# A change to a kernel

A Trainium2 kernel in raw Bass. Each change is traced through the code before it is run; then its result is given, and at the end why.

## The inputs

From the reference program:

~~~python
kernel_name = 'mk_decoder_postln_d2_seqx_r4_85ebd2'
~~~

The reference program's inputs, by name, type and shape:

~~~text
x: float32 [2, 512, 256]
ctx_1024: float32 [2, 1024, 256]
mask_1x1xSxS2_fk0: float32 [1, 1, 512, 1024]
mask_BxS2_bk0: bool [2, 1024]
L0_attn_W_qkv: float32 [256, 768]
L0_attn_b_qkv: float32 [768]
L0_attn_W_out: float32 [256, 256]
L0_attn_b_out: float32 [256]
L0_xattn_Wq: float32 [256, 256]
L0_xattn_Wk: float32 [256, 256]
L0_xattn_Wv: float32 [256, 256]
L0_xattn_Wo: float32 [256, 256]
L0_ffn_w_gate: float32 [768, 256]
L0_ffn_w_up: float32 [768, 256]
L0_ffn_w_down: float32 [256, 768]
L1_attn_W_qkv: float32 [256, 768]
L1_attn_u_qkv: float32 [768]
L1_attn_sigma_qkv: float32 [1]
L1_attn_W_proj: float32 [256, 256]
L1_attn_u_proj: float32 [256]
L1_attn_sigma_proj: float32 [1]
L1_xattn_wq: float32 [256, 256]
L1_xattn_wk: float32 [256, 256]
L1_xattn_wv: float32 [256, 256]
L1_ffn_Wr: float32 [256, 8]
L1_ffn_br: float32 [8]
L1_ffn_W1: float32 [8, 256, 256]
L1_ffn_b1: float32 [8, 256]
L1_ffn_W2: float32 [8, 256, 256]
L1_ffn_b2: float32 [8, 256]
~~~

## The kernel

This version passes the check below. Parts that the changes do not touch are left out, as marked.

~~~python
from contextlib import ExitStack
import concourse.bass as bass
from concourse import mybir
ALU = mybir.AluOpType
ACT = mybir.ActivationFunctionType
AX = mybir.AxisListType.X
F32 = mybir.dt.float32
BF16 = mybir.dt.bfloat16
U8 = mybir.dt.uint8
U32 = mybir.dt.uint32
I16 = mybir.dt.int16
U16 = mybir.dt.uint16
P = 128
B, S, S2, D = 2, 512, 1024, 256
T = B * S
C2 = B * S2
NT = T // P
NC = C2 // P
KC = D // P
H, HD = 16, 16
FI = 768
FC = FI // P
# ... lines 23 to 25 left out
QT = S // P
# ... lines 27 to 35 left out
INPUTS = ["x", "xT", "ctxT", "attn_mask", "key_pad", "L0_Wqkv", "L0_bqkv", "L0_Wout", "L0_bout",
          "WqT", "WkT", "WvT", "WoT", "w_gate", "w_up", "w_down",
          "L1_Wqkv", "L1_u_qkv", "L1_sigma_qkv", "L1_Wproj", "L1_u_proj", "L1_sigma_proj",
# ... lines 39 to 42 left out
def build(nc, t, out):
    ctx = ExitStack()
    with ctx:
# ... lines 46 to 53 left out
        ones = sb("ones", [P, P])
# ... lines 55 to 81 left out
        psum = ctx.enter_context(nc.psum_tensor("psum", [P, 8 * 512], F32))
        ps = [psum[:, 512 * i:512 * i + 512] for i in range(8)]
# ... lines 84 to 88 left out
        maskn = [[R2[:, 4096 + 1024 * q:5120 + 1024 * q] for q in range(QT)],
# ... lines 90 to 113 left out
        maskraw = R4[:, 0:4096].rearrange("p (t n) -> p t n", t=QT)
        vs1 = R4[:, 0:2048].rearrange("p (t n) -> p t n", t=NT)
        padv = [R1[:, 7168:8192], wq0[:].rearrange("p c s n -> p (c s n)")]
        R3u, R3w = R3[:, 0:1024], R3[:, 1024:3072]
        xwkT = cs[:, 0, 0:512].rearrange("p (c n) -> p c n", c=KC)
        xwv = cs[:, 0, 512:1024].rearrange("p (c n) -> p c n", c=KC)
        xwqT = cs[:, 1, 0:512].rearrange("p (c n) -> p c n", c=KC)
# ... lines 121 to 131 left out
        diag = work[1][:, 0:P]
# ... lines 133 to 139 left out
        loaded = {n: sem("ld_" + n) for n in (
            "stage_a", "stage_b", "ctx", "qk0", "ropes", "consts", "ffn", "l1", "moe", "moe2", "misc", "masks", "xw", "xctx", "moe_w")}
# ... lines 142 to 145 left out
        def sg(name):
            if name not in S_:
                S_[name] = sem(name)
            return S_[name]
# ... lines 150 to 168 left out
        def chain(eng, s, count):
            def link(ins):
                count[0] += 1
                ins.then_inc(s, 1)
                eng.wait_ge(s, count[0])
            return link
        def wait(eng, s, v):
            if not isinstance(v, int) or v > 0:
                eng.wait_ge(s, v)
        def since(eng, p, name, v):
            if not isinstance(v, int) or v > 0 or p["prev"]:
                wait(eng, sg(name), v + p["base"][name])
        def of_rows(eng, name, key, v):
            if v > 0:
                eng.wait_ge(sg(name), NT * "013".index(key) + v)
        def of_norm(eng, name, k, v):
            if v > 0:
                eng.wait_ge(sg(name), NT * k + v)
# ... lines 187 to 197 left out
        def product_a(eng, qkv, h0, h1):
            q, k, v = thirds(qkv)
            n = h1 - h0
            return eng.tensor_tensor(prodA.rearrange("p (h g d) -> p h g d", h=H, g=H)[:, h0:h1],
                                     q[:, h0:h1].unsqueeze(2).broadcast_to([P, n, H, HD]),
                                     k.unsqueeze(1).broadcast_to([P, n, H, HD]), ALU.mult)
        def product_b(eng, qkv, h0, h1):
            q, k, v = thirds(qkv)
            n = h1 - h0
            return eng.tensor_tensor(prodB.rearrange("p (g h d) -> p g h d", g=H, h=H)[:, :, h0:h1],
                                     esc.rearrange("p (h g) -> p g h", h=H)[:, :, h0:h1].unsqueeze(3)
                                     .broadcast_to([P, H, n, HD]),
                                     v.unsqueeze(2).broadcast_to([P, H, n, HD]), ALU.mult)
# ... lines 211 to 217 left out
        def over_pairs(eng, body, p, unrolled=False):
# ... lines 219 to 223 left out
            with eng.Fori(1, H // 2 - 1) as i:
# ... lines 225 to 227 left out
        col = lambda ap, n: ap.unsqueeze(2).broadcast_to([*ap.shape, n])
        def wnat(w):
            a = (R4[:, 0:1536], downT[:].rearrange("p c n -> p (c n)"),
                 qks.rearrange("p a b -> p (a b)").bitcast(F32))[w]
            return a.rearrange("p (r n) -> p r n", r=FC if w < 2 else KC)
# ... lines 233 to 243 left out
        rows = R1[:, NT * ROW:2 * NT * ROW].rearrange("p (e n) -> p e n", e=NE)
        plain = R1[:, 4352:6400].rearrange("p (t n) -> p t n", t=NT)
        fin = R4[:, 0:2048].rearrange("p (e n) -> p e n", e=NE)
        gated = R3[:, 2048:4096].rearrange("p (e n) -> p e n", e=NE)
        w1s = R2[:, 4096:8192].rearrange("p (e c n) -> p e c n", e=NE, c=KC)
        w2s = R2[:, 0:4096].rearrange("p (e c n) -> p e c n", e=NE, c=KC)
        ein = R3[:, 0:2048].rearrange("p (c n) -> p c n", c=KC)
        ones_b, upper_b = keyok[:, 0:P], keyok[:, P:2 * P]
        ohot_b = keyok[:, 2 * P:2 * P + NT * NE]
        hT = wqkv0[:, 0, 0:512].rearrange("p (s f n) -> p s f n", s=2, f=KC)
        b1s = sb("b1s", [P, NE, KC])
        brow = sb("brow", [P, NE])
        wr = sb("wr", [P, KC, NE])
        scol = sb("scol", [P, NE])
        eid = sb("eid", [P, NE])
        slot_to, token = sb("slot_to", [P, NT], U32), sb("token", [P, NE], U32)
        lg, sub, ex, tmp = [sb(f"route{n}", [P, NT, NE]) for n in range(4)]
        nlmax, esum, first, pos, slot = [sb(f"rs{n}", [P, NT, 1]) for n in range(5)]
        blank = sb("blank", [P, ROW])
        mv_e, row_var, row_rstd = sb("mv_e", [P, NE, 2]), sb("row_var", [P, NE]), sb("row_rstd", [P, NE])
# ... lines 264 to 279 stand in the diff
            of_rows(act, "aT_ready", key, i + 1)
            wait(act, sg("y" + key), i - 1)
            copy(attT[:, i % 2, :, :], ps[(0 if i < QT else 4) + i % 2][:, 0:2 * P].rearrange("p (c n) -> p c n", c=KC))\
                .then_inc(sg("aT_copied"), 1)
        def turned_att(act, copy, i, key):
            of_rows(act, "aT_ready", key, i + 1)
            wait(act, sg("y" + key), i - 1)
            copy(attT[:, i % 2, :, :], ps[7][:, 0:2 * P].rearrange("p (c n) -> p c n", c=KC))\
                .then_inc(sg("aT_copied"), 1)
        def kpart(n):
            return small_parts[n % 2]
        def qpart(n, base=6):
            if base < 6:
                a = R1[:, 4096 + 768 * n:]
            else:
                a = R3[:, 768 * n:] if n < 4 else R1[:, (0, 4096)[n // 2 % 2] + 2048 + 768 * (n % 2):]
            a = a[:, 0:768]
            return a.bitcast(BF16).rearrange("p (a n) -> p a n", a=3)
        def chunk1(n):
# ... lines 299 to 334 left out
        def _(sp):
            def load(dst, src, name):
                sp.dma_start(dst, src).then_inc(loaded[name], 16)
# ... lines 338 to 340 left out
            load(first_bias, t["L0_bqkv"].unsqueeze(0), "stage_a")
# ... lines 342 to 346 left out
            sp.wait_ge(loaded["stage_b"], 16)
# ... lines 348 to 358 left out
            load(padbytes, t["key_pad"].unsqueeze(0).broadcast_to([P, C2]), "ropes")
# ... lines 360 to 363 left out
            def store(st, stored, dst, parts, m, c):
                for r0, nr, a0, step in runs(parts):
                    src = st[:, a0:a0 + nr, :] if step else st[:, a0:a0 + 1, :].broadcast_to([P, nr, 512])
                    sp.dma_start(dst[r0:r0 + nr, m * P:m * P + P, c * 512:c * 512 + 512].rearrange("a p n -> p a n"),
                                 src).then_inc(stored, 16)
            def store_late(n):
                first, last = late_first[n], late_last[n].unsqueeze(1)
                if n < 2:
                    for r0, nr, src in ((0, 3, first[:, 0:1, :].broadcast_to([P, 3, 512])),
                                        (3, 2, first[:, 1:2, :].broadcast_to([P, 2, 512])), (5, 1, last)):
# ... lines 374 to 380 left out
            def swap(n, key, pair, done):
                sp.wait_ge(sg(key + "_copied"), n + 1)
# ... lines 383 to 398 left out
            load(maskraw, t["attn_mask"].rearrange("(t p) n -> p t n", p=P), "masks")
# ... lines 400 to 405 left out
            first_heads(sp, passes[0], q0_parts, k0_parts)
            sp.wait_ge(sg("y0"), NT)
            for n in range(4):
                swap(4 + n, "k0", (late_k[n], late_k_swapped[n]), "k0_swapped")
            for n in range(2, 4):
                swap(n, "q0", raw_q[n], f"q0_swapped{n}")
            for i in range(1, H // 2):
                head(sp, passes[0], q0_parts, k0_parts, i, 0)
                head(sp, passes[0], q0_parts, k0_parts, i, 1)
                if i >= 2:
                    sp.wait_ge(sg("part_last"), 6 + i - 2 + 1)
                    store_late(i - 2)
            sp.wait_ge(batch_stored[1], 48 * 2)
            sp.wait_ge(part_stored[1], 48 * 2 + 64 * 4)
            first_heads(sp, passes[1], q0_parts, k0_parts)
            load(wnat(1), t["w_gate"].rearrange("(r p) n -> p r n", p=P), "ffn")
            sp.wait_ge(sg("mask"), 3)
            load(wnat(0), t["w_up"].rearrange("(r p) n -> p r n", p=P), "ffn")
            load(wqkv1[:], kcv(t["L1_Wqkv"]), "l1")
# ... lines 425 to 437 stand in the diff
            load(w1s, t["W1"].rearrange("e (c p) n -> p e c n", p=P), "moe_w")
            sp.wait_ge(sg("y_ffn"), NT)
            for k in range(2):
                load(b2s[k], t["b2"][4 * k:4 * k + 4].unsqueeze(0).broadcast_to([P, 4, D]), "moe")
            load(wr[:], t["Wr"].rearrange("(c p) n -> p c n", p=P), "moe")
            load(brow[:], t["br"].unsqueeze(0).broadcast_to([P, NE]), "moe")
            load(b1s[:], t["b1"], "moe")
            load(scol[:], t["slot_cols"], "moe2")
            load(eid[:], t["expert_ids"].unsqueeze(0).broadcast_to([P, NE]), "moe2")
            for n in range(8):
                w, m, c = chunk1(n)
                sp.wait_ge(sg("part_last"), 12 + n + 1)
                store(qpart(n), batch_stored[c], (q1_parts, k1_parts)[w], (PART_Q, PART_K)[w], m, c)
                if n == 4:
                    sp.wait_ge(batch_stored[0], 48 * 6)
                    first_heads(sp, passes[2], q1_parts, k1_parts)
            other_heads(sp, passes[2], q1_parts, k1_parts)
            sp.wait_ge(batch_stored[1], 48 * 6)
            first_heads(sp, passes[3], q1_parts, k1_parts)
            other_heads(sp, passes[3], q1_parts, k1_parts)
            sp.wait_ge(sg("blank"), 1)
            sp.dma_start(slot_in.rearrange("(e p) n -> p e n", p=P), blank[:].unsqueeze(1).broadcast_to([P, NE, ROW]))\
# ... lines 460 to 474 left out
        def _(pe):
            def mm(o, l, r, a, z):
                return pe.matmul(o, l, r, start=a, stop=z, skip_group_check=True)
            def busy(n, bank):
                for _ in range(n):
                    mm(ps[bank][:, 0:P], ones[:], ones[:], True, True)
            pe.wait_ge(sg("consts_on_chip"), 1)
            busy(12, 7)
            pe.wait_ge(loaded["stage_a"], 80)
            def qkv(i):
                wait(pe, sg("qkv_copied"), i)
                if i == 1:
                    pe.wait_ge(loaded["stage_b"], 64)
                for n in range(2):
                    o = ps[n][:, 0:384]
                    for c in range(KC):
                        mm(o, xT[:, c, i * P:i * P + P], wqkv0[:, c, n * 384:n * 384 + 384], c == 0, False)
                    b = slice(n * 384, n * 384 + 384)
                    if i == 0:
                        m = mm(o, ones[0:1, :], first_bias[:, b], False, True)
                    else:
                        m = mm(o, ones_rows, bias_rows[:, b], False, True)
                m.then_inc(sg("qkv_ready"), 1)
            def context_k(i):
                if i == 0:
                    pe.wait_ge(loaded["ctx"], 48)
                m_, n_ = i % KC, i // KC
                wait(pe, sg("k0_copied"), i - 1)
                for c in range(KC):
                    m = mm(ps[2 + i % 2][:], wkk[:, c, m_ * P:m_ * P + P], ctxT[:, c, n_ * 512:n_ * 512 + 512],
                           c == 0, c == KC - 1)
                m.then_inc(sg("k0_ready"), 1)
            def context_v(i):
                for s in range(2):
                    tile = 2 * i + s
                    wait(pe, sg("v0_copied"), tile - 1)
                    for c in range(KC):
                        m = mm(ps[4 + s][:, 0:D], ctxT[:, c, tile * P:tile * P + P], wvv[:, c, :],
# ... lines 513 to 520 left out
            def mixed_projected(i):
                of_rows(pe, "aT_copied", "0", i + 1)
                wait(pe, sg("added0"), i)
                for c in range(KC):
                    mm(ps[6][:, 0:D], attT[:, i % 2, c, :], wout0[:, c, :], c == 0, False)
                mm(ps[6][:, 0:D], ones_rows, bias_rows[:, 3 * D:4 * D], False, True).then_inc(sg("y0"), 1)
            def turn_att(i, key):
                of_rows(pe, "aT_copied", key, i - 1)
                for c in range(KC):
                    m = pe.transpose(ps[(0 if i < QT else 4) + i % 2][:, c * P:c * P + P],
                                     att[:, i, c * P:c * P + P], ident[:])
                m.then_inc(sg("aT_ready"), 1)
            def project_att(i, w, key):
                of_rows(pe, "aT_copied", key, i + 1)
                wait(pe, sg("added" + key), i - 1)
                for c in range(KC):
                    m = mm(ps[(2 if i < QT else 6) + i % 2][:, 0:D], attT[:, i % 2, c, :], w[:, c, :], c == 0, c == KC - 1)
                m.then_inc(sg("y" + key), 1)
            def project_second(w, key):
                turn_att(QT, key)
                for i in range(QT, NT):
# ... lines 542 to 547 stand in the diff
                for g in range(H):
                    m = mm(ps[6][:, 256:512], ident[:], prodB[:, g * D:g * D + D], g == 0, g == H - 1)
                m.then_inc(sg("mix_sum"), 1)
            def first_rows_turned():
                for g in range(2):
                    of_norm(pe, "normed", 0, 2 * g + 2)
                    of_norm(pe, "xT_copied", 0, 2 * g)
                    for k in range(4):
                        m = pe.transpose(ps[2][:, k * P:k * P + P],
                                         X[:, 2 * g + k // 2, k % 2 * P:k % 2 * P + P], ident[:])
                    m.then_inc(sg("xT_turned"), 2)
            def q0_projected(n):
                m_, c_ = n % KC, n // KC
                wait(pe, sg("q0_copied"), n - 1)
                for c in range(KC):
                    m = mm(ps[2 + n % 2][:], wq0[:, c, 0, m_ * P:m_ * P + P], xT[:, c, c_ * 512:c_ * 512 + 512],
                           c == 0, c == KC - 1)
                m.then_inc(sg("q0_ready"), 1)
            qkv(0)
            for i in range(NT):
                if i == 1:
                    pe.wait_ge(loaded["misc"], 48)
                if i >= 1:
                    mix_sum(i - 1)
                if i + 1 < NT:
                    qkv(i + 1)
                else:
                    pe.wait_ge(loaded["qk0"], 32)
                    pe.wait_ge(sg("k0_copied"), 4)
                    of_norm(pe, "xT_copied", 0, QT)
                    q0_projected(0)
                    q0_projected(1)
                if i >= 1:
                    mixed_turned(i - 1)
                if i % 2 == 0:
                    context_k(i // 2)
                if i >= 1:
                    mixed_projected(i - 1)
                if i == 6:
# ... lines 587 to 592 stand in the diff
            pe.wait_ge(sg("q0_copied"), 2)
            for n in range(4, 8):
                context_k(n)
            def weights_transposed(n, weights):
                for w, rows, cols in weights:
                    pe.wait_ge(sg("dequantised"), w + 1)
                    wn = wnat(w)
                    blocks = [(r, c) for c in range(cols) for r in range(rows)]
                    for g in range(0, 12, 4):
                        wait(pe, sg("wT_copied"), n - 1)
                        for k, (r, c) in enumerate(blocks[g:g + 4]):
                            m = pe.transpose(ps[n % 2][:, k * P:k * P + P], wn[:, r, c * P:c * P + P], ident[:])
                        m.then_inc(sg("wT_ready"), 1)
                        n += 1
                pe.wait_ge(sg("wT_copied"), n)
            def ln_transposes(k, first=0, last=NT, bank=0):
                for i in range(first, last):
                    of_norm(pe, "normed", k, i + 1)
                    of_norm(pe, "xT_copied", k, i - 1)
# ... lines 612 to 614 left out
            def spectral(w):
# ... lines 616 to 618 left out
                for a in range(0, n, P):
                    for c in range(KC):
                        m = mm(ps[7][:, at + a // P:at + a // P + 1], wt[:, c, a:a + P],
                               small[:, 8 + 2 * w + c:9 + 2 * w + c], c == 0, c == KC - 1)
                m.then_inc(sg("sn_ready"), 1)
            pe.wait_ge(sg("qkv_copied"), NT)
            ln_transposes(0, QT, NT)
            of_norm(pe, "xT_copied", 0, NT)
# ... lines 627 to 630 left out
            def attend(p):
                if not p["prev"]:
                    wait(pe, sg("pass"), passes.index(p))
                def score(p, i, j):
# ... lines 635 to 641 left out
                    for a in range(0, w, 512):
                        e = min(w, a + 512)
                        bank = 2 * (j % 2) + a // 512 if p["full"] else j % 4
                        m = mm(ps[bank][:, 0:e - a],
# ... lines 646 to 659 left out
                def values(p, i, s, half):
# ... lines 661 to 664 left out
                    if not p["full"]:
                        for n, (g, k, q0, q1) in enumerate(CAUSAL_SHARES):
                            m = mm(ps[6][32 * g:32 * g + 32, q0:q1], vst[:, s, k, :], pT[s][:, k, q0:q1], n < 4,
                                   g % 2 == 0 or n >= 4)
                    for g in range(4) if p["full"] else ():
                        k = 4 * half + g
                        m = mm(ps[6][32 * g:32 * g + 32, :], vst[:, s, k, :], pT[s][:, k, :], half == 0, k >= p["kb"] - 4)
# ... lines 672 to 681 left out
                def first_rows(step):
                    key, w = ("1", wo0) if p["full"] else ("3", wproj1)
# ... lines 684 to 686 left out
                    if step < QT:
                        turn_att(step, key)
                    if step == 1:
                        since(pe, p, "maxed", 8 * H // 2)
                    if step > 0:
                        project_att(step - 1, w, key)
# ... lines 693 to 719 left out
                        values(p, H // 2 - 1, 1, half)
                    first_rows(3)
                    back(p, H // 2 - 1, 1)
                    first_rows(4)
                    since(pe, p, "summed", H)
            attend(passes[0])
            attend(passes[1])
            def ahead_bank(n):
                wait(pe, sg("ahead_copied"), n - 3)
                return ps[2 + n % 4]
            def ahead_key(n, b, g):
                o, m_, h = ahead_bank(n), g % KC, g // KC
                for c in range(KC):
                    m = mm(o[:], xwkq[:, c, m_ * P:m_ * P + P], xctxT[b][:, c, h * 512:h * 512 + 512], c == 0, c == KC - 1)
                m.then_inc(sg("ahead_ready"), 1)
            def ahead_value(n, g):
                o = ahead_bank(n)
                for k in range(2):
                    for c in range(KC):
# ... lines 739 to 756 stand in the diff
                if n < 2:
                    pe.wait_ge(sg("xq_ready"), h + 1)
                if n == 2:
                    pe.wait_ge(sg("ahead_copied"), 1)
                for c in range(KC):
# ... lines 762 to 772 stand in the diff
                gate_up(n)
            spectral(0)
            spectral(1)
            pe.wait_ge(sg("xproj_copied"), KC)
            pe.wait_ge(loaded["xctx"], 32)
            pe.wait_ge(sg("gu_copied"), 4 * FC)
            for g in range(3):
                ahead_key(1 + g, 1, g)
            amax_spread(2)
            weights_transposed(6, ((2, KC, FC),))
            ahead_value(4, 2)
            amax_spread(3)
            ahead_key(5, 1, 3)
            for g in range(3, 6):
                ahead_value(3 + g, g)
            pe.wait_ge(sg("sn_squared"), 1)
            mm(ps[7][:, 16:28], ones[:], small[:, 28:40], True, True).then_inc(sg("sn_summed"), 1)
            for g in range(4):
                ahead_key(9 + g, 0, g)
            for g in range(6, 8):
# ... lines 793 to 795 left out
            amax_spread(4)
            busy(10, 2)
            for i in range(NT):
                pe.wait_ge(sg("hq_ready"), i + 1)
                wait(pe, sg("added_ffn"), i - 1)
                for f in range(FC):
                    m = mm(ps[4 + i % 2][:, 0:D], ffn_u[:, f, i * P:i * P + P], downT[:, f, :], f == 0, f == FC - 1)
                m.then_inc(sg("y_ffn"), 1)
            pe.wait_ge(sg("w1_scaled"), 1)
            for n in range(8):
                w_, m_, c_ = chunk1(n)
                if n % 4 == 0:
                    ln_transposes(2, QT * c_, QT * c_ + QT)
                    of_norm(pe, "xT_copied", 2, QT * c_ + QT)
                f0 = w_ * D + m_ * P
                wait(pe, sg("qk1_copied"), n - 1)
                for c in range(KC):
                    m = mm(ps[2 + n % 2][:], wqkv1[:, c, f0:f0 + P], xT[:, c, c_ * 512:c_ * 512 + 512],
# ... lines 814 to 817 left out
                for i in range(2 * n - 8, 2 * n - 6) if n >= 4 else ():
                    wait(pe, sg("v1_copied"), i - 1)
                    for c in range(KC):
                        m = mm(ps[4 + i % 2][:, 0:D], xT[:, c, i * P:i * P + P], wqkv1[:, c, 2 * D:3 * D],
# ... lines 822 to 825 left out
            pe.wait_ge(loaded["consts"], 32)
            for g, q0, q1 in ((0, 320, 512), (1, 0, 320), (2, 0, 128), (2, 448, 512), (3, 0, 256)):
                mm(ps[6][32 * g:32 * g + 32, q0:q1], ones[:, 0:32], causal[:, 0:q1 - q0], True, True)
# ... lines 829 to 832 left out
            def x_score(i):
                wait(pe, sg("x_exped"), i - 1)
                for n in range(2):
                    for c in range(KC):
                        m = mm(ps[2 * (i % 2) + n][:], xT[:, c, i * P:i * P + P],
                               xkey[i // QT][:, c, n * 512:n * 512 + 512], c == 0, c == KC - 1)
                m.then_inc(sg("x_scored"), 1)
            def x_turn(i):
                pe.wait_ge(sg("x_exped"), i + 1)
                for half in range(2):
                    wait(pe, sg("x_pT%d" % half), i)
# ... lines 844 to 847 left out
            def x_out(i):
                wait(pe, sg("added4"), i - 1)
                for k in range(8):
# ... lines 851 to 853 left out
                    m = mm(ps[6 + i % 2][:, 0:D], xpT[:, i % 2, k, :], xval[n // 2][:, n % 2 * D:n % 2 * D + D],
# ... lines 855 to 857 left out
            of_norm(pe, "xT_copied", 3, QT)
            x_score(0)
            ln_transposes(3, QT, NT, 4)
            of_norm(pe, "xT_copied", 3, NT)
# ... lines 862 to 868 left out
            pe.wait_ge(loaded["moe"], 16 * 5)
            for h in range(2):
                for i in range(QT * h, QT * h + QT):
                    of_norm(pe, "normed", 4, i + 1)
# ... lines 873 to 875 left out
                for i in range(QT * h, QT * h + QT):
                    of_norm(pe, "xT_copied", 4, i + 1)
                    for c in range(KC):
                        m = mm(ps[4][:, i * NE:i * NE + NE], xT[:, c, i * P:i * P + P], wr[:, c, :], c == 0, c == KC - 1)
                m.then_inc(sg("logits"), 1)
                busy(6, 2)
                pe.wait_ge(sg("one_hot"), h + 1)
                pe.wait_ge(sg("count_consts"), 1)
                for s_ in range(QT * h + QT):
                    t0, t1 = max(s_, QT * h), QT * h + QT
                    m = mm(ps[5][:, t0 * NE:t1 * NE], ones_b if s_ else upper_b, ohot_b[:, (t0 - s_) * NE:(t1 - s_) * NE],
                           s_ == 0, s_ == t1 - 1)
                m.then_inc(sg("counted"), 1)
                if h == 0:
                    busy(2, 2)
            def rows_turned(e):
                pe.wait_ge(sg("rows_gated"), e + 1)
                wait(pe, sg("ein_copied"), e - 1)
                for c in range(KC):
                    m = pe.transpose(ps[6 + e % 2][:, c * P:c * P + P], gated[:, e, c * P:c * P + P], ident[:])
                m.then_inc(sg("rows_turned"), 1)
            def hidden(e):
                pe.wait_ge(sg("ein_copied"), e + 1)
                for f in range(KC):
                    wait(pe, sg("h_done"), 2 * e + f - 3)
                    for c in range(KC):
                        m = mm(ps[4 * (e % 2) + f][:, 0:P], w1s[:, e, c, f * P:f * P + P], ein[:, c, e * P:e * P + P],
# ... lines 903 to 909 stand in the diff
            for e in range(NE):
                if e + 2 < NE:
                    rows_turned(e + 2)
                if e + 1 < NE:
                    hidden(e + 1)
                wait(pe, sg("combined"), e - 1)
                for f in range(KC):
                    pe.wait_ge(sg("h_done"), 2 * e + f + 1)
                    m = mm(ps[2 + e % 2][:, 0:D], hT[:, e % 2, f, :], w2s[:, e, f, :], f == 0, f == KC - 1)
                m.then_inc(sg("eo_ready"), 1)
        @block.scalar
        def _(act):
            ca = [0]
            link = chain(act, ch_s, ca)
            def copy(o, i):
                return act.activation(o, i, ACT.Copy)
            def load(dst, src, name):
                act.dma_start(dst, src).then_inc(loaded[name], 16)
            act.wait_ge(sg("consts_on_chip"), 1)
            act.activation(small[:, 475:476], ones[:, 0:1], ACT.Exp)
            act.wait_ge(loaded["stage_a"], 80)
            load(small[:, 24:25], t["L1_sigma_qkv"].unsqueeze(0).broadcast_to([P, 1]), "ffn")
            load(small[:, 25:26], t["L1_sigma_proj"].unsqueeze(0).broadcast_to([P, 1]), "ffn")
            def k0_part0(n):
                st = kpart(n)
                wait(act, part_stored[n % 2], 48 * (n // 2))
# ... lines 936 to 940 left out
            def qkv_in(i):
                act.wait_ge(sg("qkv_ready"), i + 1)
                wait(act, sg("prod2_ready"), i - 1)
                for n in range(2):
                    m = copy(qkvs[i % 2][:, n * 384:n * 384 + 384], ps[n][:, 0:384])
                m.then_inc(sg("qkv_copied"), 1)
            def wT_out(n, weights):
                for w in weights:
                    dst = (upT[:], gateT, downT[:])[w].rearrange("p a b -> p (a b)")
                    for g in range(3):
                        act.wait_ge(sg("wT_ready"), n + 1)
                        copy(dst[:, g * 512:g * 512 + 512], ps[n % 2][:]).then_inc(sg("wT_copied"), 1)
                        n += 1
            def xT_out(k, first=0, last=NT, bank=0):
                for i in range(first, last):
                    of_norm(act, "xT_turned", k, i + 1)
                    copy(xT[:, :, i * P:i * P + P], ps[bank + i % 2][:, 0:2 * P].rearrange("p (c n) -> p c n", c=KC))\
                        .then_inc(sg("xT_copied"), 1)
            def first_xT_out():
                for g in range(2):
                    of_norm(act, "xT_turned", 0, 2 * g + 2)
                    copy(xT[:, :, 2 * g * P:2 * g * P + 2 * P].rearrange("p c (t n) -> p c t n", t=2),
                         ps[2][:].rearrange("p (t c n) -> p c t n", t=2, c=KC)).then_inc(sg("xT_copied"), 2)
# ... lines 964 to 973 left out
            for i in range(NT):
# ... lines 975 to 978 left out
                wait(act, sg("prod2_ready"), i)
# ... lines 980 to 987 left out
                if i % 2 == 0:
                    act.wait_ge(sg("k0_ready"), n + 1)
                    wait(act, sg("k0_roped"), n - 1)
# ... lines 991 to 1013 left out
            def attend(p):
                if not p["prev"]:
                    wait(act, sg("pass"), passes.index(p))
# ... lines 1017 to 1036 left out
                key = "1" if p["full"] else "3"
                def body(i, last):
                    first = isinstance(i, int) and i == 0
                    q, before = (p["prev"], H // 2 - 1) if first else (p, i - 1)
                    for j in range(8):
# ... lines 1042 to 1059 left out
                        if last and not p["next"] and j == 7:
                            turned_att_pair(act, copy, 0, key)
# ... lines 1062 to 1064 left out
                if not p["next"]:
                    out_pT(p, H // 2 - 1, 7)
                    turned_att_pair(act, copy, 1, key)
                    if p["full"]:
                        out_oT(p, H // 2 - 1, 0)
                    turned_att_pair(act, copy, 2, key)
                    out_oT(p, H // 2 - 1, 1)
                    turned_att_pair(act, copy, 3, key)
# ... lines 1073 to 1076 left out
            def ahead_out(n, dst):
                act.wait_ge(sg("ahead_ready"), n + 1)
                copy(dst, ps[2 + n % 4][:]).then_inc(sg("ahead_copied"), 1)
# ... lines 1080 to 1088 left out
            def gu_out(n):
                dst = (ffn_g, ffn_u)[n // (2 * FC)]
                f, h = n // 2 % FC, n % 2
                act.wait_ge(sg("gu_ready"), n + 1)
                copy(dst[:, f, h * 512:h * 512 + 512], ps[n % 4][:]).then_inc(sg("gu_copied"), 1)
            def gate_int(f):
                act.activation(g16[f], ffn_g[:, f, :], ACT.Copy, scale=scl(INV + 2)).then_inc(sg("g_int"), 1)
            def row_sum(n, src, dst):
                act.activation(src, src, ACT.Copy, accum_out=small[:, dst:dst + 1]).then_inc(sg(n), 1)
            act.wait_ge(sg("consts_on_chip"), 1)
            act.activation(small[:, 473:474], ones[:, 0:1], ACT.Sigmoid)
            for m_ in range(KC):
                act.wait_ge(sg("xproj_ready"), m_ + 1)
                copy(xwkq[:, m_, :], ps[4 + m_][:, 0:D]).then_inc(sg("xproj_copied"), 1)
# ... lines 1103 to 1134 left out
            act.activation(small[:, 474:475], ones[:, 0:1], ACT.Exp)
# ... lines 1136 to 1150 left out
            def qk1_in(n):
                act.wait_ge(sg("qk1_ready"), n + 1)
                wait(act, sg("part_rest"), 6 + n - 2)
# ... lines 1154 to 1170 left out
            for i in range(NT):
                act.wait_ge(sg("x_maxed"), i + 1)
                wait(act, sg("x_turned1"), i - 1)
# ... lines 1174 to 1178 left out
                wait(act, sg("y4"), i - 1)
                copy(xpT[:, i % 2, 0:4, :], ps[4][:].rearrange("p (k q) -> p k q", k=4)).then_inc(sg("x_pT0"), 1)
            for h in range(2):
                for i in range(QT * h, QT * h + QT):
                    of_norm(act, "xT_turned", 4, i + 1)
                    copy(xT[:, :, i * P:i * P + P], turned_row(i).rearrange("p (c n) -> p c n", c=KC))\
                        .then_inc(sg("xT_copied"), 1)
# ... lines 1186 to 1196 left out
            def relu(e):
                for f in range(KC):
                    act.wait_ge(sg("h_ready"), 2 * e + f + 1)
                    wait(act, sg("eo_ready"), e - 1)
                    act.activation(hT[:, e % 2, f, :], ps[4 * (e % 2) + f][:, 0:P], ACT.Relu, bias=b1s[:, e, f:f + 1])\
                        .then_inc(sg("h_done"), 1)
            act.wait_ge(loaded["moe"], 16 * 5)
# ... lines 1204 to 1218 left out
        def _(dve):
# ... lines 1220 to 1222 left out
            dve.memset(ones[:], 1.0).then_inc(sg("consts_on_chip"), 1)
            dve.memset(ones_rows, 1.0)
            link(dve.memset(bias_rows, 0.0))
            dve.wait_ge(loaded["stage_a"], 80)
            link(dve.tensor_copy(bias_parts[:, 0, :], bias_col))
            link(TT(bias_left, bias_col, bias_parts[:, 0, :], ALU.subtract))
            link(dve.tensor_copy(bias_parts[:, 1, :], bias_left))
            TT(bias_parts[:, 2, :], bias_left, bias_parts[:, 1, :], ALU.subtract).then_inc(sg("bias_split"), 1)
            def block_max(w, g0, g1):
                wn = wnat(w).rearrange("p r n -> p (r n)").rearrange("p (g n) -> p g n", n=QB)
# ... lines 1233 to 1236 left out
            def residual(i, k, psum, ready, count, key):
                dve.wait_ge(ready, count)
                link(TT(X[:, i, :], X[:, i, :], psum, ALU.add))
                dve.nop().then_inc(sg("added" + key), 1)
                moments(i)
            def moments(i, src=None, dst=None):
                link(dve.bn_stats(stats[:, i % 2, :], X[:, i, :] if src is None else src))
                link(dve.bn_aggr(mv[:, i, :] if dst is None else dst, stats[:, i % 2, :]))
            def ln_rows(k, g):
                dve.wait_ge(sg("rstd_ready"), 2 * k + g + 1)
                for i in range(4 * g, 4 * g + 4):
                    TS(gx[:, i, 0:D] if k == 4 else X[:, i, :], X[:, i, :], mv[:, i, 0:1], rstd[:, i:i + 1],
                       ALU.subtract, ALU.mult).then_inc(sg("normed"), 1)
            def ln_step(k, i, between=None):
# ... lines 1251 to 1256 left out
                if i == NT - 1:
# ... lines 1258 to 1260 left out
                    of_norm(dve, "normed", k, NT)
# ... lines 1262 to 1266 left out
            for i in range(NT):
                dve.wait_ge(sg("qkv_copied"), i + 1)
# ... lines 1269 to 1274 left out
                TT(s3, s3, col(mmax, H), ALU.subtract).then_inc(sg("score_sub"), 1)
# ... lines 1276 to 1279 left out
                wait(dve, sg("mix_sum"), i)
                product_b(dve, qkvs[i % 2], 0, H).then_inc(sg("prod2_ready"), 1)
                dve.wait_ge(sg("prod2_ready"), i + 1)
                if i == 1:
                    dve.wait_ge(loaded["misc"], 48)
# ... lines 1285 to 1292 left out
            def part_rest(n, base):
                dve.wait_ge(sg("part_first"), base + n + 1)
                TT(work[2 + n % 2], chunk_in(n, base), qpart(n, base)[:, 0, :], ALU.subtract).then_inc(sg("part_rest"), 1)
            def part2(n, base):
                dve.wait_ge(sg("part_second"), base + n + 1)
                TT(qpart(n, base)[:, 2, :], work[2 + n % 2], qpart(n, base)[:, 1, :], ALU.subtract).then_inc(sg("part_last"), 1)
# ... lines 1299 to 1306 left out
            def masked_between():
                dve.wait_ge(sg("padv"), 1)
                mask_tile(dve, link, 0, 2)
            ln_step(0, NT - 1, masked_between)
            mask_tile(dve, link, 0, 3)
            dve.nop().then_inc(sg("mask"), 1)
            def attend(p):
# ... lines 1314 to 1316 left out
                def row_max(p, i, j):
# ... lines 1318 to 1321 left out
                    mk = maskn[p["b"]][j % 4] if p["full"] else causal[:, S - w:S]
                    if p["full"]:
                        dve.wait_ge(sg("mask"), 2 + p["b"])
                    else:
                        dve.wait_ge(loaded["consts"], 32)
# ... lines 1327 to 1348 left out
                def normalise_heads(p):
# ... lines 1350 to 1353 left out
                    TT(att[:, p["b"] * QT:p["b"] * QT + QT, :].rearrange("p t (h d) -> p t h d", h=H),
                       osum[:, :, :, 0:HD], rden[:].unsqueeze(3).broadcast_to([P, QT, H, HD]), ALU.mult)\
# ... lines 1356 to 1360 left out
                def body(i, last):
                    first = isinstance(i, int) and i == 0
                    q, before = (p["prev"], H // 2 - 1) if first else (p, i - 1)
                    for j in range(8):
# ... lines 1365 to 1378 left out
                        if p is passes[1] and 1 <= i <= 3 and j in (3, 7):
                            step = 2 * (i - 1) + j // 4
                            if step == 0:
                                dve.wait_ge(loaded["ffn"], 16 * 4)
# ... lines 1383 to 1387 left out
                if not p["next"]:
                    out_pT(p, H // 2 - 1, 7)
                    n, key = (1, "1") if p["full"] else (3, "3")
                    first_row = lambda i: residual(i, n, ps[2 + i % 2][:, 0:D], sg("y" + key), i + 1, key)
# ... lines 1392 to 1412 left out
            def scale_begin(col0, k):
                link(dve.tensor_reduce(scl(AMX + 7), small[:, col0:col0 + k], AX, ALU.max))
                TS(diag, ident[:], scl(AMX + 7), None, ALU.mult).then_inc(sg("amax_col"), 1)
                spread[0] += 1
            def scale_end(n, unit):
                dve.wait_ge(sg("amax_spread"), spread[0])
                link(dve.tensor_reduce(scl(AMX + 7), ps[6][:, 0:P], AX, ALU.max))
                if unit is not None:
                    link(TT(scl(AMX + 7), scl(AMX + 7), unit, ALU.mult))
                link(TS(scl(SCL + n), scl(AMX + 7), 1.0 / QMAX, 1e-12, ALU.mult, ALU.max))
                link(dve.reciprocal(scl(INV + n), scl(SCL + n)))
                if unit is not None:
                    link(TT(scl(INV + n), scl(INV + n), unit, ALU.mult))
                dve.nop().then_inc(sg("scaled"), 1)
            def scale_of(n, col0, k, unit):
                scale_begin(col0, k)
                scale_end(n, unit)
            def rounded(dst, src, n):
                link(TS(dst, src, scl(INV + n), MAGIC, ALU.mult, ALU.add))
# ... lines 1432 to 1439 stand in the diff
            block_max(2, 0, 48)
            block_scales(2)
            for f in range(FC):
                dve.wait_ge(sg("gu_copied"), 2 * f + 2)
                link(amax(AMX + f, ffn_g[:, f, :]))
            scale_of(2, AMX, FC, scl(SCL))
            link(TS(scl(UNIT), scl(SCL + 2), 1.0 / 65536.0, None, ALU.mult))
            def up_amax(f):
                dve.wait_ge(sg("gu_copied"), 2 * FC + 2 * f + 2)
                link(amax(AMXU + f, ffn_u[:, f, :]))
            def gated(f):
                dve.wait_ge(sg("s_int"), f + 1)
                link(TT(ffn_s[:, f, :], g16[f], s16[f], ALU.mult))
                link(amax(AMX + f, ffn_s[:, f, :]))
            for f in range(FC - 1):
                up_amax(f)
                gated(f)
            up_amax(FC - 1)
            scale_begin(AMXU, FC)
# ... lines 1459 to 1468 left out
            def hidden_rounded(i):
                o = ffn_u[:, :, i * P:i * P + P]
                dve.wait_ge(sg("h_rounded"), i + 1)
                TS(o, o, MAGIC, None, ALU.subtract).then_inc(sg("hq_ready"), 1)
# ... lines 1473 to 1507 left out
            def route(h):
                t_ = slice(QT * h, QT * h + QT)
                wide = lambda a: a[:, t_, :].broadcast_to([P, QT, NE])
                across = lambda a: a[:].unsqueeze(1).broadcast_to([P, QT, NE])
# ... lines 1512 to 1525 left out
            def place(h):
# ... lines 1527 to 1533 left out
                dve.scalar_tensor_tensor(slot_to[:, t_].unsqueeze(2), pos[:, t_, :], float(NE * CAP), slot[:, t_, :],
                                         ALU.add, ALU.add).then_inc(sg("slot_to"), 1)
            dve.wait_ge(loaded["moe"], 16 * 5)
            dve.wait_ge(loaded["moe2"], 32)
            link(dve.tensor_copy(gx[:, :, D + 1], scol[:]))
            x_max(0)
            for i in range(NT):
# ... lines 1541 to 1543 left out
                wait(dve, sg("y4"), i - 1)
# ... lines 1545 to 1559 left out
            for i in range(NT):
                dve.wait_ge(sg("rstd_ready"), 2 * 5 + i // QT + 1)
                TS(plain[:, i, :], gx[:, i, 0:D], mv[:, i, 0:1], rstd[:, i:i + 1], ALU.subtract, ALU.mult)\
# ... lines 1563 to 1576 left out
            def norm_row(e):
                dve.wait_ge(sg("row_rstd"), e // 2 + 1 if e < 6 else e - 2)
                TS(fin[:, e, :], fin[:, e, :], mv_e[:, e, 0:1], row_rstd[:, e:e + 1], ALU.subtract, ALU.mult)\
# ... lines 1580 to 1592 left out
        def _(pool):
# ... lines 1594 to 1601 left out
            def k0_rest(n):
                pool.wait_ge(sg("part_first"), n + 1)
                TT(work[1], work[0], kpart(n)[:, 0, :], ALU.subtract).then_inc(sg("part_rest"), 1)
            def k0_part2(n):
                st = kpart(n)
                pool.wait_ge(sg("part_second"), n + 1)
                TT(st[:, 2, :], work[1], st[:, 1, :], ALU.subtract).then_inc(sg("part_last"), 1)
# ... lines 1609 to 1625 left out
                rstd_half(k, 1)
            pool.wait_ge(loaded["ropes"], 48)
            TS(keyok[:], padbytes, -1.0, 1.0, ALU.mult, ALU.add).then_inc(sg("keyok"), 1)
            pool.wait_ge(sg("keyok"), 1)
            for i in range(NT):
                n = i // 2
                if i == 5:
                    rstd_half(0, 0)
                if i % 2:
                    k0_rope(n)
                elif n >= 1:
                    k0_part2(n - 1)
                if i % 2:
                    k0_rest(n)
                else:
                    k0_turned(n)
            k0_part2(3)
            for n in range(2):
                pool.wait_ge(sg(f"q0_swapped{n}"), 32)
# ... lines 1645 to 1652 stand in the diff
                c0 = 0 if n < 2 else (n - 2) // KC * 512
                if n < 2:
                    pool.wait_ge(sg("q0_copied"), 2 + n + 1)
                    pool.wait_ge(sg(f"q0_swapped{2 + n}"), 32)
                if n == 2:
                    pool.wait_ge(sg("k0_copied"), 8)
                    pool.wait_ge(sg("k0_swapped"), 32 * 8)
                link(TT(raw, raw, cs[:, 0, c0:c0 + 512], ALU.mult))
                link(TT(swapped, swapped, cs[:, 1, c0:c0 + 512], ALU.mult))
                link(TT(raw, raw, swapped, ALU.add))
                if n >= 2:
                    link(TT(raw, raw, keyok[:, S2 + c0:S2 + c0 + 512], ALU.mult))
            def late_split(n):
                raw, first = late_raw[n], late_first[n]
                link(pool.tensor_copy(first[:, 0, :], raw))
                link(TT(raw, raw, first[:, 0, :], ALU.subtract))
                link(pool.tensor_copy(first[:, 1, :], raw))
                if n == 0:
                    pool.wait_ge(sg("part_last"), 6)
                TT(late_last[n], raw, first[:, 1, :], ALU.subtract).then_inc(sg("part_last"), 1)
            def late_mask(q):
                mask_tile(pool, link, 1, q)
                if q == QT - 1:
                    pool.nop().then_inc(sg("mask"), 1)
            def dequantise(w, step):
                wn = wnat(w).rearrange("p r n -> p (r n)").rearrange("p (g n) -> p g n", n=QB)
# ... lines 1679 to 1720 left out
            pool.wait_ge(loaded["l1"], 80)
            at = 0
            for w, c in ((0, 0), (0, 1), (1, 0), (1, 1)):
                n = (3 * D, D)[w]
                TT(R3w[:, at:at + n], (wqkv1, wproj1)[w][:, c, :], R3u[:, 768 * w:768 * w + n], ALU.mult)\
# ... lines 1726 to 1741 left out
            pool.wait_ge(loaded["ffn"], 64)
# ... lines 1743 to 1747 left out
            pool.wait_ge(loaded["consts"], 32)
            pool.tensor_copy(ones_b, ones[:])
# ... lines 1750 to 1790 left out
def kernel(**inputs):
# ... lines 1792 to 1802 left out
    a = {
# ... lines 1804 to 1809 left out
        "w_down": i["L0_ffn_w_down"], "L1_Wqkv": i["L1_attn_W_qkv"], "L1_u_qkv": i["L1_attn_u_qkv"],
        "L1_sigma_qkv": i["L1_attn_sigma_qkv"], "L1_Wproj": i["L1_attn_W_proj"], "L1_u_proj": i["L1_attn_u_proj"],
# ... lines 1812 to 1815 left out
        "upper": np.triu(np.ones((P, P), np.float32)), "causal_neg": causal,
# ... lines 1817 to 1829 left out
~~~

## The check

Each version is built for the chip and then run in the instruction-level simulator with its race detector on. The run must end, and the outputs must be finite and agree with the reference within bounds. A version can fail by a data race, a semaphore race, a deadlock, NaN or inf, wrong values, a read of memory that it has not written, or a refusal by the build. The simulator fills memory that was never written with NaN and refuses most reads of bytes that still belong to an earlier tile.

## Change 1, to the kernel above

~~~diff
--- before.py
+++ after.py
@@ -264,16 +264,19 @@
         mv = sb("mv", [P, NT, 2])
         stats = sb("stats", [P, 2, 6])
         rstd = sb("rstd", [P, NT])
-        def mask_tile(eng, link, b, q):
+        def mask_begin(eng, link, b, q):
             ok = keyok[:, b * S2:b * S2 + S2]
-            dst = maskn[b][q]
             if q in (0, 2):
                 eng.wait_ge(loaded["masks"], 16)
             if q == 0:
                 link(eng.tensor_scalar(padv[b], ok, -PAD_SCORE, PAD_SCORE, ALU.mult, ALU.add))
                 eng.nop().then_inc(sg("padv"), 1)
-            link(eng.tensor_tensor(dst, maskraw[:, q, :], ok, ALU.mult))
-            link(eng.tensor_tensor(dst, padv[b], dst, ALU.subtract))
+            link(eng.tensor_tensor(maskn[b][q], maskraw[:, q, :], ok, ALU.mult))
+        def mask_end(eng, link, b, q):
+            link(eng.tensor_tensor(maskn[b][q], padv[b], maskn[b][q], ALU.subtract))
+        def mask_tile(eng, link, b, q):
+            mask_begin(eng, link, b, q)
+            mask_end(eng, link, b, q)
         def turned_row(i):
             return ps[(0, 1, 2, 3, 6, 7, 0, 1)[i]][:, 0:D]
         def turned_att_pair(act, copy, i, key):
@@ -425,13 +428,13 @@
             load(wproj1[:], kcv(t["L1_Wproj"]), "l1")
             other_heads(sp, passes[1], q0_parts, k0_parts)
             sp.wait_ge(sg("pass"), 2)
-            load(R3u[:, 0:768], t["L1_u_qkv"].unsqueeze(0).broadcast_to([P, 3 * D]), "l1")
-            load(R3u[:, 768:1024], t["L1_u_proj"].unsqueeze(0).broadcast_to([P, D]), "l1")
-            load(wnat(2), t["w_down"].rearrange("(r p) n -> p r n", p=P), "l1")
             load(xwqT, kcv(t["x_wqT"]), "xw")
             load(xwkT, kcv(t["x_wkT"]), "xw")
             load(xwv, kcv(t["x_wv"]), "xw")
             load(xctxT[0], kcv(t["ctxT"])[:, :, 0:S2], "xctx")
+            load(R3u[:, 0:768], t["L1_u_qkv"].unsqueeze(0).broadcast_to([P, 3 * D]), "l1")
+            load(R3u[:, 768:1024], t["L1_u_proj"].unsqueeze(0).broadcast_to([P, D]), "l1")
+            load(wnat(2), t["w_down"].rearrange("(r p) n -> p r n", p=P), "l1")
             sp.wait_ge(sg("xq_ready"), 2)
             load(xctxT[1], kcv(t["ctxT"])[:, :, S2:C2], "xctx")
             sp.wait_ge(sg("scaled"), 5)
@@ -542,6 +545,14 @@
                     if i + 1 < NT:
                         turn_att(i + 1, key)
                     project_att(i, w, key)
+                    if i >= NT - 2 and key == "1":
+                        if i == NT - 2:
+                            pe.wait_ge(loaded["xw"], 48)
+                        cross_weights(i - NT + 2)
+            def cross_weights(m_):
+                for c in range(KC):
+                    m = mm(ps[4 + m_][:, 0:D], xwkT[:, c, m_ * P:m_ * P + P], xwqT[:, c, :], c == 0, c == KC - 1)
+                m.then_inc(sg("xproj_ready"), 1)
             def mix_sum(i):
                 pe.wait_ge(sg("prod2_ready"), i + 1)
                 wait(pe, sg("added0"), i)
@@ -587,6 +598,8 @@
                     pe.wait_ge(sg("k0_copied"), 3)
                     first_rows_turned()
                 context_v(i)
+            wait(pe, sg("qkv_copied"), NT)
+            busy(18, 0)
             mix_sum(NT - 1)
             mixed_turned(NT - 1)
             mixed_projected(NT - 1)
@@ -739,18 +752,18 @@
                         m = mm(o[:, k * D:k * D + D], xctxT[g // 4][:, c, (2 * g + k) % 8 * P:(2 * g + k) % 8 * P + P],
                                xwv[:, c, :], c == 0, c == KC - 1)
                 m.then_inc(sg("ahead_ready"), 1)
+            def amax_spread(n):
+                pe.wait_ge(sg("amax_col"), n + 1)
+                mm(ps[6][:, 0:P], ones[:], diag, True, True).then_inc(sg("amax_spread"), 1)
             pe.wait_ge(sg("pass"), 2)
             project_second(wo0, "1")
             ln_transposes(1, 0, QT)
             of_norm(pe, "xT_copied", 1, QT)
             weights_transposed(0, ((0, FC, KC), (1, FC, KC)))
+            amax_spread(0)
             ln_transposes(1, QT, NT)
-            pe.wait_ge(loaded["xw"], 48)
             pe.wait_ge(loaded["xctx"], 16)
             ahead_value(0, 0)
-            def amax_spread(n):
-                pe.wait_ge(sg("amax_col"), n + 1)
-                mm(ps[6][:, 0:P], ones[:], diag, True, True).then_inc(sg("amax_spread"), 1)
             def gate_up(n):
                 w, f, h = 1 - n // (2 * FC), n // 2 % FC, n % 2
                 wait(pe, sg("gu_copied"), n - 3)
@@ -762,11 +775,6 @@
                     m = mm(ps[n % 4][:], (upT[:], gateT)[w][:, c, f * P:f * P + P],
                            attq[:, c, h * 512:h * 512 + 512], c == 0, c == KC - 1)
                 m.then_inc(sg("gu_ready"), 1)
-            amax_spread(0)
-            for m_ in range(KC):
-                for c in range(KC):
-                    m = mm(ps[4 + m_][:, 0:D], xwkT[:, c, m_ * P:m_ * P + P], xwqT[:, c, :], c == 0, c == KC - 1)
-                m.then_inc(sg("xproj_ready"), 1)
             for n in range(4 * FC):
                 if n == 2 * FC + 2:
                     amax_spread(1)
@@ -903,7 +911,7 @@
                                c == 0, c == KC - 1)
                     m.then_inc(sg("h_ready"), 1)
             pe.wait_ge(loaded["moe_w"], 32)
-            busy(40, 7)
+            busy(62, 7)
             rows_turned(0)
             rows_turned(1)
             hidden(0)
@@ -1432,8 +1440,8 @@
                 return TS(dst, dst, MAGIC, None, ALU.subtract)
             amax_rows(1)
             scale_of(0, AMX, 2, None)
-            of_norm(dve, "xT_copied", 1, NT)
             for h in range(2):
+                of_norm(dve, "xT_copied", 1, QT * h + QT)
                 half_x = slice(h * 512, h * 512 + 512)
                 rounded(attq[:, :, half_x], xT[:, :, half_x], 0).then_inc(sg("xq_ready"), 1)
             dve.wait_ge(loaded["l1"], 80)
@@ -1645,8 +1653,10 @@
                 TT(raw_q[n][1], raw_q[n][1], cs[:, 1, 0:512], ALU.mult).then_inc(sg("q0_sined"), 1)
             pool.wait_ge(sg("prod2_ready"), NT)
             mask_tile(pool, link, 0, 0)
+            mask_begin(pool, link, 0, 1)
             rstd_half(0, 1)
-            mask_tile(pool, link, 0, 1)
+            of_norm(pool, "normed", 0, NT)
+            mask_end(pool, link, 0, 1)
             pool.nop().then_inc(sg("mask"), 1)
             def late_rope(n):
                 raw, swapped = late_raw[n], late_swapped[n]
~~~

### Trace

1. The hunks, in order.
 - `mask_tile` is split into `mask_begin` and `mask_end`, which touch `maskn`, `padv`, `padv` semaphore and `loaded["masks"]`.
 - SP issues the three `xw` loads and `xctxT[0]` ahead of the two `R3u` loads and `wnat(2)`.
 - `project_second` calls `cross_weights(0)` and `cross_weights(1)`: banks 4 and 5, semaphores `xw` and `xproj_ready`.
 - PE gets `wait qkv_copied NT; busy(18, 0)`: bank 0.
 - `amax_spread` is defined earlier, `amax_spread(0)` (bank 6) runs before `ln_transposes(1, QT, NT)`, and the `xw` wait goes.
 - The old `amax_spread(0)` and cross-weight block before the `gate_up` loop goes.
 - `busy(40, 7)` becomes `busy(62, 7)`.
 - DVE's wait `xT_copied` NT becomes a wait per half, QT*h+QT.
 - Pool puts `mask_begin(0, 1)` before `rstd_half(0, 1)` and waits for `normed` before `mask_end`.

2. The mask split. `mask_tile` still runs begin then end, with the same instructions and `link` after each, so the DVE and late Pool callers are unchanged. For Pool's q = 1, `mask_begin` needs no `padv` and no new load; `maskraw` was waited for at q = 0. The product stays in `maskn[0][1]` until `mask_end`. Nothing printed writes that tile in between.

3. Can Pool's `of_norm(pool, "normed", 0, NT)` deadlock? It needs `normed` >= 8. DVE's last `ln_rows(0, 1)` waits `rstd_ready` >= 2, given by `rstd_half(0, 1)`, which Pool issues before the wait. DVE's `masked_between` waits `padv` >= 1, given in Pool's `mask_tile(pool, link, 0, 0)`, also earlier. No cycle is visible. The `mask` increment comes after, so readers of `maskn[0]` only start later.

4. SP order. All seven loads stand behind `sp.wait_ge(sg("pass"), 2)`, and no wait stood between those that were swapped. Counts are the same: `xw` 48, `xctx` 16, `l1` 5 x 16 = 80 (wqkv1, wproj1, two `R3u`, w_down). Each semaphore is only read at its full count for the group, so the order of completion does not matter. Closed.

5. `cross_weights` and bank 4. `turn_att(6)` wrote `ps[4]`; ACT reads it and increments `aT_copied`. At i = 6 PE runs `turn_att(7)` into `ps[5]`, then `project_att(6)` with `of_rows(pe, "aT_copied", "1", 7)`. So ACT's read of bank 4 is complete when `cross_weights(0)` writes it. At i = 7, `project_att(7)` waits row count 8, so bank 5 is free for `cross_weights(1)`. The operands: `loaded["xw"]` >= 48 is waited for at i = 6, and SP needs only `pass` 2, already met when PE starts `project_second`. The "3" call is excluded by `key == "1"`.

6. Do banks 4 and 5 survive until ACT copies them? After `project_second`, PE uses banks 0 and 1 (`ln_transposes`, `weights_transposed`), 6 (`amax_spread`), 2 (`ahead_value(0, 0)`), 0 to 3 (`gate_up`), and 7 (`spectral`). Further `ahead_` banks come after `pe.wait_ge(sg("xproj_copied"), KC)`. The results survive, and ACT merely finds `xproj_ready` already raised.

7. `busy(18, 0)`. Bank 0 was last written by `qkv(7)` and read by `qkv_in(7)`, which increments `qkv_copied` to 8. The added wait asks for 8. Can it block? The following `mix_sum(7)` already waits `prod2_ready` >= 8, and DVE's product for i = 7 comes after `dve.wait_ge(sg("qkv_copied"), 8)`, so the wait was implied already. No accumulation group is open in bank 0: each `qkv` group ended with its bias matmul. Closed.

8. Early `amax_spread(0)`. It writes `ps[6][:, 0:P]` after `amax_col` >= 1. Bank 6's earlier readers are DVE residuals for the second rows (`project_att` puts them in `ps[6 + i % 2]`), linked before DVE's `scale_begin`. Does DVE need the second half of xT before raising `amax_col`? The body of `amax_rows` is left out; the old code waited for `xT_copied` NT only after `scale_of`, so no printed line makes it depend on the later transposes. Not a finding.

9. The DVE half wait. For h = 0 it is `xT_copied` >= 8 + 4 = 12, and DVE reads columns 0 to 511 of `xT`, which are tiles 0 to 3. For h = 1 it is 16, columns 512 to 1023. The data that DVE reads is ready in both. The meaning of `xq_ready` has changed, though: value 1 used to imply `xT_copied` 16 and now implies only 12. Who relied on that?

10. SP waits `xq_ready` 2, which still implies 16. PE's `gate_up` has `if n < 2: pe.wait_ge(sg("xq_ready"), h + 1)` with `h = n % 2`. For n = 0 that is `xq_ready` >= 1; `wait(pe, sg("gu_copied"), n - 3)` is -3 and emits nothing. It then writes all 512 columns of `ps[n % 4]` = `ps[0]`.

11. What is in bank 0 then? `ln_transposes(1, QT, NT)` runs with bank 0; ACT's matching copy reads `ps[bank + i % 2]`, so tiles 4 and 6 use `ps[0]`, 5 and 7 `ps[1]`. Waits in the loop are `xT_copied` >= 8 + i - 1:
 - i = 4: 11; i = 5: 12; i = 6: 13 (tile 4 copied, bank 0 free).
 - i = 7: 14 (tile 5 copied, bank 1 free).
 The loop ends with ACT's copies of tile 6 (count 15, bank 0) and tile 7 (16, bank 1) not waited for.

12. Does anything after the loop and before `gate_up(0)` wait for count 15? The sequence is `pe.wait_ge(loaded["xctx"], 16)`, a load by SP gated by `pass`; `ahead_value(0, 0)` on bank 2, whose wait has value -3 and is not emitted; then `gate_up(0)` waiting `xq_ready` >= 1. The `ahead_copied` >= 1 wait, which would carry ACT's progress, stands at n == 2. The removed block held no wait on ACT either; the old protection was `xq_ready` through `xT_copied` NT. Lines 612 to 614 are the rest of the loop body of `ln_transposes`; the explicit `of_norm(pe, "xT_copied", 1, QT)` after the first call shows that the helper does not drain itself.

13. So PE's first `gate_up` matmul into bank 0 and ACT's read of tile 6 from bank 0 have no order. By the Trainium skill's PSUM page, engines must be kept apart by semaphores per bank and quadrant, and TensorE writing while ScalarE reads the same bank collides or corrupts. `gate_up(1)` on bank 1 waits `xq_ready` 2, hence 16, and is safe.

14. `busy(62, 7)` only lengthens a run of matmuls into the same bank at the same place; count alone changes.

15. Weighing. The moved matmuls, load order, mask split and early bank 6 write close. The relaxed `xT_copied` wait removes the only edge between ACT's copy of tile 6 and the overwriting of `ps[0]` by `gate_up(0)`. The missing edge is there on every schedule, even where timing happens to keep the accesses apart. The forecast is a data race on PSUM bank 0.

Verdict before the run: it fails with a data race (chance of passing: 10 in 100).

### Result

The version failed with a data race.

~~~text
PsumBankConflict: PSUM bank conflict (core 0): PE WRITE(psum) and the earlier Activation READ(psum) both use PSUM bank 0, partitions 0-31, and nothing orders them: the earlier instruction is Activation instruction #390 and engine PE is only synchronized with Activation instructions through #389.
Prior Instruction I-4958 : ACT Activation wait:S[xT_turned]>=15 out=[dt.float32@xT_s_set+768:[[2048, 128], [1024, 2], [1, 128]]] in=[dt.float32@psum_set:[[4096, 128], [1, 256]], 0, 1, 0] func=ActivationFunctionType.Copy  update:S[xT_copied]++1
Current Instruction I-2048 :  PE Matmult wait:S[xq_ready]>=1 out=[dt.float32@psum_set:[[4096, 128], [1, 512]]] in=[dt.float32@att_set:[[2048, 128], [1, 512]], dt.float32@R4_set+6144:[[8192, 128], [1, 128]]] start_tensor_calc=True stop_tensor_calc=False tile_size=(128, 128) tile_position=(0, 0) 
~~~

## Trying a fix

Steps 10 to 13 found this fault. The earlier read, Activation #390, waits `xT_turned` >= 15, which is 8 + 7: tile 6 in bank 0. PE is synchronized only through #389, tile 5. A repair can make `gate_up(0)` wait for `xT_copied` 15 while DVE keeps its half wait.

~~~diff
--- before.py
+++ after.py
@@ -770,4 +770,5 @@
                 if n < 2:
                     pe.wait_ge(sg("xq_ready"), h + 1)
+                    of_norm(pe, "xT_copied", 1, NT - 1 + h)
                 if n == 2:
                     pe.wait_ge(sg("ahead_copied"), 1)
~~~

For n = 0 the new wait asks for 8 + 7 = 15, the copy of tile 6 from bank 0; for n = 1 it asks for 16, which `xq_ready` 2 already implies. All eight transposes are issued before, and the old `xq_ready` 1 rested on count 16, so no new cycle is likely. Step 9's half wait stays. What remains is a later fault that the first one hid, perhaps in left-out lines around the moved cross weights. Chance of passing: 88 in 100.

The patched version failed with a semaphore race.

~~~text
SemaphoreRace: SP (I-294) increments semaphore 113:ld_xctx from 16 to 32 and is not ordered after PE (I-2043)'s wait for it >= 16, which can be met by SP (I-289) (incremented it to 16) and also by this update: on hardware the wait may pass after either.
~~~

### A second try, on top of the first

The first fault is gone, and another one that it hid now shows. SP's load of `xctxT[1]` raises `ld_xctx` from 16 to 32, unordered after PE's `pe.wait_ge(loaded["xctx"], 16)` and after the first load's increment. SP waits only for `xq_ready` 2. DVE raises it after `scale_of(0, AMX, 2, None)`, whose `scale_end` waits for `amax_spread`. In the old order `amax_spread(0)` stood behind PE's `xctx` wait, so `xq_ready` 2 implied it. Moving `amax_spread(0)` ahead of `ln_transposes(1, QT, NT)` cut that edge; step 4's claim of full counts misses this 16 of 32. A repair must order the second increment after the wait or after the increment it counted. An SP wait for `xctx` 16 before the second load gives the latter and keeps the early `amax_spread(0)`.

~~~diff
--- before.py
+++ after.py
@@ -437,4 +437,5 @@
             load(wnat(2), t["w_down"].rearrange("(r p) n -> p r n", p=P), "l1")
             sp.wait_ge(sg("xq_ready"), 2)
+            sp.wait_ge(loaded["xctx"], 16)
             load(xctxT[1], kcv(t["ctxT"])[:, :, S2:C2], "xctx")
             sp.wait_ge(sg("scaled"), 5)
~~~

The second `xctx` load is now issued only once the first has counted its full 16, so its increment cannot help to meet PE's wait. The new wait cannot deadlock: SP has already issued the load it waits for. PE's later wait for 32 is unchanged. The `xw` wait asks for that group's full 48. The remaining risk is another order that rested on the late `amax_spread(0)`, likely only in left-out lines. Chance of passing: 86 in 100.

The patched version passed the check.

The run confirms both edges in the simulator, not on a chip. The patch cures both faults and keeps every hunk. For n = 1 the added `xT_copied` wait is redundant, since `xq_ready` 2 implies 16. Against the changed version, the second wait gives up the overlap of the two `xctx` loads, which the passing kernel did not have either. "A repair must order the second increment" is too strong: a semaphore of its own for `xctxT[1]`, waited for beside the first, would also serve.

## Why change 1 failed

For bank 0 the deciding rule, from the Trainium skill's PSUM page, is that two engines must be ordered per bank and quadrant. In the passing kernel DVE waited for all eight copies before either `xq_ready` increment, so that signal protected `gate_up`. The page says that an overlap raises `PSUM_COLLISION` and that colliding reads mostly return wrong data, so results on a chip can be wrong when the accesses meet (not run).

The second fault has its own rule. An increment that a wait for at least a count did not count is safe when it is ordered after the wait, or after the increments that the wait counted. The Trainium skill's DMA page gives the reason: the engines of a DMA finish on their own, so with two loads in flight on one semaphore their increments can add up to 16 before the first has landed. `ahead_value(0, 0)` could then read parts of `xctxT[0]` too early (not run on a chip).

The trace in hindsight. Steps 9 to 13 decided the first fault and hold.

Step 4 is false where it says "Each semaphore is only read at its full count for the group": PE waits for `xctx` 16 while two loads raise it to 32. Step 8 asked only about bank 6 and DVE's data, and missed that the late place of `amax_spread(0)` also held back SP's second load. Step 15 then counts the early bank 6 write as closed. The swapped order of the loads plays no part in the race.

Step 8's claim about bank 6's readers rests on left-out lines; the runs report no fault there.

To carry over. When a wait is split into halves or a matmul that other engines await is moved earlier, list every consumer downstream of that signal and recount what each value waited for still guarantees: PSUM bank reuse, and loads sharing a semaphore read at a partial count.
